# A change to a kernel

A Trainium2 kernel in raw Bass. Each change is traced through the code before it is run; then its result is given, and at the end why.

## The inputs

From the reference program:

~~~python
kernel_name = 'mk_seq_postln_d2_jaxref_r4_ad9d0a'
~~~

The reference program's inputs, by name, type and shape:

~~~text
L0_attn_x: float32 [2, 2048, 256]
L0_attn_ln1_g: float32 [256]
L0_attn_ln1_b: float32 [256]
L0_attn_in_proj_w: float32 [256, 1024]
L0_attn_conv_w: float32 [512, 1, 4]
L0_attn_conv_b: float32 [512]
L0_attn_x_proj_w: float32 [512, 32]
L0_attn_dt_proj_w: float32 [16, 512]
L0_attn_dt_proj_b: float32 [512]
L0_attn_A_log: float32 [512, 16]
L0_attn_D_skip: float32 [512]
L0_attn_out_proj_w: float32 [512, 256]
L0_attn_ln2_g: float32 [256]
L0_attn_ln2_b: float32 [256]
L0_attn_q_w: float32 [256, 256]
L0_attn_k_w: float32 [256, 64]
L0_attn_v_w: float32 [256, 64]
L0_attn_o_w: float32 [256, 256]
L0_attn_ln3_g: float32 [256]
L0_attn_ln3_b: float32 [256]
L0_attn_w1: float32 [256, 1024]
L0_attn_w2: float32 [1024, 256]
L0_attn_w3: float32 [256, 1024]
L0_ffn_centroids: float32 [8, 256]
L0_ffn_ln_g: float32 [256]
L0_ffn_ln_b: float32 [256]
L0_ffn_w1: float32 [8, 256, 1024]
L0_ffn_b1: float32 [8, 1024]
L0_ffn_w2: float32 [8, 1024, 256]
L0_ffn_b2: float32 [8, 256]
L1_attn_alpha: float32 []
L1_attn_Wq: float32 [256, 256]
L1_attn_bq: float32 [256]
L1_attn_Wk: float32 [256, 256]
L1_attn_bk: float32 [256]
L1_attn_Wv: float32 [256, 256]
L1_attn_bv: float32 [256]
L1_attn_W_o: float32 [16, 16, 16]
L1_attn_Wfc: float32 [256, 256]
L1_attn_bfc: float32 [256]
L1_ffn_w1: float32 [256, 1024]
L1_ffn_b1: float32 [1024]
L1_ffn_w2: float32 [1024, 256]
L1_ffn_b2: float32 [256]
~~~

## The kernel

This version passes the check below. Parts that the changes do not touch are left out, as marked.

~~~python
from contextlib import ExitStack
import numpy as np
import concourse.bass as bass
from concourse import mybir
F32 = mybir.dt.float32
BF16 = mybir.dt.bfloat16
I32 = mybir.dt.int32
U32 = mybir.dt.uint32
ALU = mybir.AluOpType
ACT = mybir.ActivationFunctionType
AX = mybir.AxisListType
P = 128
B, L, D = 2, 2048, 256
T = B * L
NT = T // P
TPB = L // P
KD = D // P
CH = 512
TPC = CH // P
NC = T // CH
EPS = 1e-5
DI, DS, DC = 512, 16, 4
ND = DI // P
H, DH = 16, 16
# ... lines 25 to 29 left out
FF = 1024
NF = FF // P
E = 8
CAP = T // E
WA_COLS, WB_COLS = 6144, 8192
class Chain:
    def __init__(self, eng, sem):
        self.eng, self.sem, self.n = eng, sem, 0
    def restart(self):
        self.eng.sem_clear(self.sem)
        self.n = 0
    def post(self, ins):
        ins.then_inc(self.sem, 1)
        self.n += 1
    def join(self):
        self.eng.wait_ge(self.sem, self.n)
# ... lines 46 to 48 left out
class Core:
    def __init__(self, nc, ctx, args, out):
        self.nc, self.ctx, self.a, self.out = nc, ctx, args, out
        sb = self.sb(ctx)
        self.X = sb("X", [P, NT, D], F32)
        self.WA = sb("WA", [P, WA_COLS], F32)
        self.WB = sb("WB", [P, WB_COLS], F32)
        self.ident = sb("ident", [P, P], F32)
        self.identb = sb("identb", [P, P], BF16)
        self.stats = sb("stats", [P, NT, 6], F32)
        self.mean = sb("mean", [P, NT], F32)
        self.rstd = sb("rstd", [P, NT], F32)
        self.lnt = sb("lnt", [P, 3, NT], F32)
        self.slots = sb("slots", [P, NT], U32)
        self.sorted = nc.dram_tensor("sorted", (T, D), F32, kind="Internal").ap()
        self.hidden = nc.dram_tensor("hidden", (T, D), F32, kind="Internal").ap()
        self.PS = ctx.enter_context(nc.psum_tensor("PS", [P, 8, CH], F32))
        self.chain_v = nc.alloc_semaphore("chain_v")
        self.chain_a = nc.alloc_semaphore("chain_a")
        self.first_sem = self.chain_a.num + 1
        self.stage_sems = []
        self.pool_sems = 0
    def sb(self, ctx):
        return lambda name, shape, dt: ctx.enter_context(self.nc.sbuf_tensor(name, shape, dt))
    def sem(self, name):
        self.stage_sems.append(
            self.nc.alloc_semaphore(name, num=self.first_sem + len(self.stage_sems)))
        return self.stage_sems[-1]
    def pool_dma_sem(self, name):
# ... lines 78 to 83 stand in the diff
            self.nc.release_semaphore(s)
        self.stage_sems = []
    def sems(self, stage, names):
        return [self.sem(f"{stage}_{n}") for n in names.split()]
def each_tile(eng, body, n=NT):
    with eng.Fori(0, n // 4) as i:
        for j in range(4):
            body(4 * i + j)
def row_stats(dve, k, tile, rows=None):
    return dve.bn_stats(k.stats[:, tile, :], k.X[:, tile, :] if rows is None else rows)
def tiles_of(first, n):
    return slice(first, first + n) if isinstance(first, int) else bass.ds(first, n)
def variances(dve, k, chain, var_ready, first=0, n=NT):
# ... lines 97 to 105 left out
    dve.scalar_tensor_tensor(out=v, in0=d, scalar=0.25, in1=v, op0=ALU.mult,
                             op1=ALU.add).then_inc(var_ready, 1)
def inverse_roots(dve, k, chain, std_ready, turn, first=0, n=NT):
    dve.wait_ge(std_ready, turn)
    chain(dve.reciprocal(k.rstd[:, tiles_of(first, n)], k.lnt[:, 0, 0:n]))
def finish_norm_dve(dve, k, chain, var_ready, std_ready, turn=1, first=0, n=NT):
    variances(dve, k, chain, var_ready, first, n)
    inverse_roots(dve, k, chain, std_ready, turn, first, n)
def finish_norm_act(act, k, var_ready, std_ready, turn=1, n=NT):
    act.wait_ge(var_ready, turn)
    act.activation(k.lnt[:, 0, 0:n], k.lnt[:, 2, 0:n], ACT.Sqrt).then_inc(std_ready, 1)
def normalised(dve, k, out, tile, rows=None):
    rows = k.X[:, tile, :] if rows is None else rows
    one = tiles_of(tile, 1)
    return dve.tensor_scalar(out, rows, k.mean[:, one], k.rstd[:, one], ALU.subtract, ALU.mult)
def load_weight(eng, dst, src, sem):
    eng.dma_start(dst, src.rearrange("(c p) n -> p c n", p=P)).then_inc(sem, 16)
def load_columns(eng, dst, src, sem):
    eng.dma_start(dst, src.rearrange("(c p) -> p c", p=P), allow_slow_non_contiguous=True)\
        .then_inc(sem, 16)
HALF = 2
MB = ND // HALF
# ... lines 128 to 130 left out
def w_uses():
    order = []
    for c in range(-2, NC + 1):
        for kind, q, n in (("conv", c + 1, ND), ("out", c - 1, TPC // 2), ("bc", c + 1, 1),
                           ("turn", c + 2, KD), ("dt", c + 1, ND), ("xs", c + 2, ND),
                           ("gp", c + 2, ND)):
# ... lines 137 to 141 left out
def stage_mamba(k):
    nc, a, X, PS = k.nc, k.a, k.X, k.PS
    with ExitStack() as ctx:
        sb = k.sb(ctx)
# ... lines 146 to 153 left out
        gb = sb("m_gb", [P, 2, KD], F32)
# ... lines 155 to 161 left out
        sel = sb("m_sel", [96, DS, P], BF16)
# ... lines 163 to 168 left out
        hn = sb("m_hn", [P, TPC, D], F32)
        hT = sb("m_hT", [P, KD, CH], F32)
# ... lines 171 to 186 left out
        use = w_uses()
        def bank(kind, q, m=0):
            return PS[:, 5 + use[kind, q, m] % 3, :]
        def full(eng, kind, q, m=0):
            eng.wait_ge(w_full, use[kind, q, m] + 1)
        def freed(kind, q, m=0):
# ... lines 193 to 200 left out
        with nc.Block() as block:
            @block.sync
            def _(sp):
# ... lines 204 to 236 left out
            def _(pool):
                pool.memset(sel[:, :, :], 0.0).then_inc(sel_zero, 1)
                pool.wait_ge(sel_zero, 1)
                for part in range(3):
                    rows = sel[32 * part:32 * part + 32, :, :]
# ... lines 242 to 588 left out
QB = 4
# ... lines 590 to 597 left out
    scores = [[(i, CH * c, min(CH, P * (i + 1) - CH * c), P * i - CH * c, P * (c == J), 0)
               for i in range(QB * J, QB * J + QB) for c in range(J + 1)] for J in range(NJ)]
# ... lines 600 to 603 left out
    scores, turned = [], []
# ... lines 605 to 618 left out
        scores, turned = causal_windows() if causal else band_windows()
        per = 1 if causal else 2
        rate, lead, build_lead, step = (4.2, 5, 5, 0.5) if causal else (2.0, 6, 6, 0.7)
        told, multiplied, projected, gap = (3, 6, 7, 0.7) if causal else (4.5, 8.5, 10, 0.9)
# ... lines 623 to 628 left out
        acts = []
        for n, (q, _) in enumerate(self.windows):
# ... lines 631 to 633 left out
        at, when, ended, began, reached = float("inf"), [], {}, {}, {}
# ... lines 635 to 654 left out
        need = []
# ... lines 656 to 666 left out
        for b, c, begin in reversed(prepared):
# ... lines 668 to 670 left out
        for kind, way in (("rows", 1), ("out", 1), (None, -1)):
# ... lines 672 to 682 left out
        self.use, self.item, self.source, ready = {}, {}, [], {}
# ... lines 684 to 707 left out
        self.order = [a[1:] for a in sorted(acts, key=lambda a: a[0])]
        self.items = len(self.item)
def stage_attention(k, causal):
    nc, a, X, PS = k.nc, k.a, k.X, k.PS
    nk = KV // 2 if causal else NHP
    tag = "g" if causal else "w"
    plan = Plan(causal)
    order, wins, first, use = plan.order, plan.windows, plan.first, plan.use
    per = 1 if causal else 2
    KRING = 2 * NJ if causal else NJ
    slots = 3 if causal else 4
# ... lines 719 to 721 left out
    with ExitStack() as ctx:
        sb = k.sb(ctx)
        QT = k.WB[0:KM, :].bitcast(BF16).rearrange("p (u h n) -> p u h n", u=QRING, h=NHP)
        o_w = k.WA[:, 0:4 * D].rearrange("p (g n) -> p g n", g=4)
        at = 4 * D
# ... lines 727 to 769 left out
        hT = sb(tag + "_hT", [P, 2, KD, CH], F32)
# ... lines 771 to 781 left out
            return nc.dram_tensor(tag + name, shape, dt, kind="Internal").ap()
# ... lines 783 to 824 left out
        with nc.Block() as block:
# ... lines 826 to 1165 left out
            def _(dve):
# ... lines 1167 to 1189 left out
                for what, *x in order:
# ... lines 1191 to 1197 left out
                    elif what == "parts":
                        q, = x
                        J = block_of(q)[1]
# ... lines 1201 to 1421 left out
def stage_mlp(k, kind):
    nc, a, X, PS = k.nc, k.a, k.X, k.PS
    swiglu, expert, gelu = (kind == x for x in ("swiglu", "expert", "gelu"))
    tag = "f" if gelu else kind[0]
    with ExitStack() as ctx:
        sb = k.sb(ctx)
        def weights(arena, at, c):
            return arena[:, at:at + 2048].rearrange("p (c n) -> p c n", c=c)
# ... lines 1430 to 1445 left out
        hn = sb(tag + "_hn", [P, 2, TPC, D], F32)
        hT = sb(tag + "_hT", [P, 2, KD, CH], F32)
        G = sb(tag + "_G", [P, NF, CH], F32)
        sa = sb(tag + "_sa", [P, 2, CH], F32)
        io = sb(tag + "_io", [P, 2, TPC, D], F32)
# ... lines 1451 to 1454 left out
        w_e, rows_in = ([k.sem(f"{tag}_{n}{u}") for u in range(2)] for n in ("w_e", "rows"))
        stored = k.pool_dma_sem(tag + "_stored") if expert else k.sem(tag + "_stored")
        gathered = [k.pool_dma_sem(f"{tag}_gathered{u}") for u in range(NT // TPC)] \
# ... lines 1458 to 1467 left out
        with nc.Block() as block:
# ... lines 1469 to 1551 left out
            def _(act):
# ... lines 1553 to 1570 left out
                def body(c, it, u, first, last):
                    for f in range(NF):
# ... lines 1573 to 1577 left out
                        else:
                            at = NF * c + f if expert else f
                            act.activation(G[:, f, :], PS[:, f % 2, :],
                                           ACT.Gelu_apprx_tanh if expert else ACT.Gelu,
                                           bias=b1[:, bass.ds(at, 1)]).then_inc(G_ready, 1)
# ... lines 1583 to 1593 left out
            def _(dve):
# ... lines 1595 to 1603 left out
                def rows(c, u):
                    for j in range(TPC):
                        tile = TPC * c + j
                        if swiglu:
                            ins = normalised(dve, k, hn[:, u, j, :], tile)
                        else:
                            ins = dve.tensor_scalar(hn[:, u, j, :], X[:, tile, :], 1.0, None,
                                                    ALU.mult)
                        ins.then_inc(hn_ready, 1)
                def body(c, it, u, first, last):
# ... lines 1614 to 1622 left out
                    for j in range(TPC):
                        tile = TPC * c + j
                        src = PS[:, 6 + j % 2, 0:D]
                        dve.wait_ge(down, TPC * c + j + 9)
                        if swiglu:
                            dve.wait_ge(x_sum, TPC * c + j + 1)
                            ins = dve.tensor_tensor(X[:, tile, :], src, io[:, u, j, :], ALU.add)
                        elif expert:
                            dve.wait_ge(freed, c + 1)
                            ins = dve.tensor_copy(io[:, u, j, :], src)
                        else:
                            ins = dve.tensor_tensor(X[:, tile, :], src, X[:, tile, :], ALU.add)
# ... lines 1635 to 1681 left out
            def _(pe):
                pe.sem_inc(down, 8)
                if not swiglu:
                    pe.wait_ge(b_in, 16 * (4 if expert else 2))
                    pe.wait_ge(ones_set, 1)
# ... lines 1687 to 1689 left out
                if not expert:
                    pe.wait_ge(w_in, 16 * (3 if swiglu else 2))
                def transpose(c, it, u):
                    if expert:
                        pe.wait_ge(rows_in[u], 16 * it + 16)
                    else:
                        pe.wait_ge(hn_ready, TPC * c + TPC)
                    for kd in range(KD):
                        for j in range(TPC):
                            mm = pe.transpose(PS[:, 4 + kd, P * j:P * j + P],
                                              hn[:, u, j, P * kd:P * kd + P], k.ident[:, :])
                        mm.then_inc(hnT, 1)
                def body(c, it, u, first, last):
                    if expert:
                        pe.wait_ge(w_e[u], 32 * it + 32)
                    pe.wait_ge(hT_ready, KD * c + KD)
                    for f in range(NF):
                        pe.wait_ge(G_ready, NF * c + f + 1)
                        if swiglu:
                            pe.wait_ge(silu, NF * c + f + 1)
# ... lines 1710 to 1715 left out
                        mm.then_inc(up, 1)
                    if not last:
                        transpose(c + 1, it if u == 0 else it + 1, 1 - u)
                    pe.wait_ge(G_ready, NF * c + NF + 2)
                    for j in range(TPC):
                        pe.wait_ge(x_out, TPC * c + j + 7)
                        dst = PS[:, 6 + j % 2, 0:D]
                        for f in range(NF):
                            mm = pe.matmul(dst, G[:, f, P * j:P * j + P], w2[u][:, f, :],
                                           start=(f == 0), stop=(f == NF - 1 and swiglu))
                        if not swiglu:
                            mm = pe.matmul(dst, ones_row[:, :], b2[:, c if expert else 0, :],
                                           start=False, stop=True)
                        mm.then_inc(down, 1)
                transpose(0, 0, 0)
# ... lines 1731 to 1752 stand in the diff
        low = sb("r_low", [P, E, NT], F32)
        neg = sb("r_neg", [P, E, NT], F32)
        fold = sb("r_fold", [P, E, NT], F32)
# ... lines 1756 to 1765 stand in the diff
        pick = sb("r_pick", [P, NT], BF16)
        run = sb("r_run", [P, NT], F32)
        reach = sb("r_reach", [P, FAN, NT], BF16)
# ... lines 1769 to 1828 stand in the diff
                                      PS[:, 2, 0:E * NT].rearrange("p (t e) -> p e t", e=E)))
                raw = score[:, :, :].bitcast(U32)
                chain(dve.tensor_scalar(bits[every], raw, 16, None, ALU.logical_shift_right))
                chain(dve.tensor_copy(high[every], bits[every]))
                chain(dve.tensor_scalar(bits[every], raw, 0xFFFF, None, ALU.bitwise_and))
                chain.post(dve.tensor_copy(low[every], bits[every]))
                chain.post(dve.tensor_scalar(neg[every], high[every], 32768.0, None, ALU.is_ge))
# ... lines 1836 to 1838 left out
                chain(dve.tensor_tensor(fold[every], fold[every], neg[every], ALU.mult))
                chain(dve.scalar_tensor_tensor(out=high[every], in0=high[every], scalar=32769.0,
                                               in1=fold[every], op0=ALU.add, op1=ALU.add))
                chain(dve.tensor_scalar(fold[every], low[every], -2.0, 65535.0, ALU.mult, ALU.add))
                chain(dve.tensor_tensor(fold[every], fold[every], neg[every], ALU.mult))
                chain(dve.scalar_tensor_tensor(out=low[every], in0=low[every], scalar=1.0,
                                               in1=fold[every], op0=ALU.add, op1=ALU.add))
# ... lines 1846 to 1896 stand in the diff
                    search(key[:, :])
                    take_above(key[:, :])
                    chain(dve.tensor_scalar(tie[:, :], key[:, :], found, None, ALU.is_equal))
                    chain(dve.tensor_tensor(key[:, :], low[:, e, :], tie[:, :], ALU.mult))
                    search(key[:, :])
# ... lines 1902 to 1973 stand in the diff
        for stage in stages:
            stage(core)
            core.end_stage()
def constants():
    p, q = np.arange(P)[:, None], np.arange(P)[None, :]
    f32 = np.float32
    rotation = f32(1.0) / np.power(f32(10000.0), np.arange(0, DH, 2, dtype=f32) / f32(DH))
# ... lines 1981 to 2006 left out
def kernel(**inputs):
# ... lines 2008 to 2011 left out
    for name, value in {**inputs, **constants()}.items():
# ... lines 2013 to 2015 left out
        args[name] = nc.dram_tensor(f"in_{name}", v.shape, mybir.dt.from_np(v.dtype),
# ... lines 2017 to 2021 left out
~~~

## The check

Each version is built for the chip and then run in the instruction-level simulator with its race detector on. The run must end, and the outputs must be finite and agree with the reference within bounds. A version can fail by a data race, a semaphore race, a deadlock, NaN or inf, wrong values, a read of memory that it has not written, or a refusal by the build. The simulator fills memory that was never written with NaN and refuses most reads of bytes that still belong to an earlier tile.

## Change 1, to the kernel above

~~~diff
--- before.py
+++ after.py
@@ -78,6 +78,8 @@
         self.pool_sems += 1
         return self.nc.alloc_semaphore(name, num=256 - self.pool_sems)
     def end_stage(self):
+        if not self.stage_sems:
+            return
         end = self.first_sem + len(self.stage_sems)
         self.nc.all_engine_barrier(sems_to_clear=range(self.first_sem, end))
         for s in self.stage_sems:
@@ -1731,22 +1733,47 @@
                 chunks(pe, body)
 def stage_swiglu(k):
     stage_mlp(k, "swiglu")
-def stage_experts(k):
-    stage_mlp(k, "expert")
 def stage_final(k):
     stage_mlp(k, "gelu")
 FAN = 15
 STEPS = (4096, 256, 16, 1)
+ASKS = 2 * (len(STEPS) + 1) + 2
+ROWS, COLS = CAP // 32 + 1, 32
+class ExpertPlan:
+    def __init__(self):
+        acts = []
+        for e in range(E):
+            told = ASKS * (e + 1) if e < E - 1 else ASKS * (E - 1) + 1
+            begin, unit = ASKS * (e + 1) + 7.5, ASKS / 17
+            acts += [(told + 2.5, "ids", e), (told + 2.6, "copy", e), (begin, "turn", e)]
+            acts += [(begin + unit * (1 + f), "up", e, f) for f in range(NF)]
+            for j in range(TPC):
+                acts += [(begin + unit * (9 + 2 * j + h), "down", e, j, h) for h in range(2)]
+                acts.append((begin + unit * (10 + 2 * j) + 0.05, "out", e, j))
+        acts += [(g, "ask", g) for g in range(ASKS * (E - 1) + 1)]
+        self.order = [a[1:] for a in sorted(acts, key=lambda a: a[0])]
+        asks = [i for i, a in enumerate(self.order) if a[0] == "ask"]
+        self.between = [self.order[p + 1:q] for p, q in zip([-1] + asks, asks)]
+        self.after = self.order[asks[-1] + 1:]
 def stage_route(k):
     nc, a, X, PS = k.nc, k.a, k.X, k.PS
+    plan = ExpertPlan()
     with ExitStack() as ctx:
         sb = k.sb(ctx)
+        w1, w2 = ([k.WB[:, 4096 * u + at:4096 * u + at + 2048].rearrange("p (c n) -> p c n", c=c)
+                   for u in range(2)] for at, c in ((0, KD), (2048, NF)))
+        G = k.WA[:, 0:NF * CH].rearrange("p (f n) -> p f n", f=NF)
+        XN = sb("r_XN", [P, NT, D], F32)
+        hn = sb("r_hn", [P, 2, TPC, D], F32)
+        hT = sb("r_hT", [P, 2, KD, CH], F32)
+        io = sb("r_io", [P, 2, TPC, D], F32)
         gb = sb("r_gb", [P, 2, KD], F32)
+        b1r = sb("r_b1r", [E * NF, P], F32)
+        b1 = sb("r_b1", [P, E * NF], F32)
+        b2 = sb("r_b2", [P, E, D], F32)
         cent = sb("r_cent", [E, D], F32)
         centT = sb("r_centT", [P, KD, E], F32)
-        hn = sb("r_hn", [P, 2, D], F32)
-        hT = sb("r_hT", [P, 2, KD, P], F32)
-        XN = sb("r_XN", [P, NT, D], F32)
+        sT = sb("r_sT", [E, 2, CH], F32)
         score = sb("r_score", [P, E, NT], F32)
         bits = sb("r_bits", [P, E, NT], U32)
         high = sb("r_high", [P, E, NT], F32)
@@ -1756,10 +1783,9 @@
         grid = sb("r_grid", [P, len(STEPS), FAN], F32)
         before = sb("r_before", [P, P], F32)
         onesb = sb("r_onesb", [P, P], BF16)
+        onesf = sb("r_onesf", [P, P], F32)
         ones = sb("r_ones", [P, NT], F32)
         left = sb("r_left", [P, NT], F32)
-        slot = sb("r_slot", [P, NT], F32)
-        base = sb("r_base", [P, 1], F32)
         key = sb("r_key", [P, NT], F32)
         tie = sb("r_tie", [P, NT], F32)
         sel = sb("r_sel", [P, NT], F32)
@@ -1769,60 +1795,173 @@
         count = sb("r_count", [P, FAN], BF16)
         hit = sb("r_hit", [P, FAN], F32)
         one = sb("r_one", [P, 8], F32)
+        rank_bits = sb("r_rank_bits", [P, 2, NT], U32)
+        rank = sb("r_rank", [P, 2, NT], F32)
+        counting = sb("r_counting", [P, NT], F32)
+        tile_row = sb("r_tile_row", [P, NT], F32)
+        own_row = sb("r_own_row", [P, 1], F32)
+        hot = sb("r_hot", [P, NT, ROWS], BF16)
+        hot_own = sb("r_hot_own", [P, NT, ROWS], BF16)
+        hot_tile = sb("r_hot_tile", [P, NT, ROWS], BF16)
+        hot_col = sb("r_hot_col", [P, NT, COLS], BF16)
+        ids = sb("r_ids", [ROWS, 2, COLS], U32)
+        idx = sb("r_idx", [P, E, TPC], U32)
         need, found, n_hit, total = (one[:, i:i + 1] for i in range(4))
-        (w_in, var_ready, std_ready, c_T, hn_ready, hnT, hT_ready, sc_mm, asked, told,
-         summed, ranked, slots_ready) = k.sems(
-            "r", "w_in var std c_T hn_ready hnT hT_ready sc_mm asked told summed ranked slots")
-        scattered = k.pool_dma_sem("r_scattered")
-        ASKS = 2 * (len(STEPS) + 1) + 1
+        listed = nc.dram_tensor("r_listed", (E, ROWS * COLS), U32, kind="Internal").ap()
+        (w_in, b_in, var_ready, std_ready, small_T, small_out, counted, ones_set, xn, hnT, hT_ready, sc_mm,
+         sc_out, sc_T, asked, told, ranked, hot_done, ids_mm, ids_out, xn_st, up, G_ready, down,
+         x_out, combined, stat, x_norm) = k.sems(
+            "r", "w_in b_in var std small_T small_out counted ones_set xn hnT hT_ready sc_mm "
+            "sc_out sc_T asked told ranked hot ids_mm ids_out xn_st up G_ready down "
+            "x_out combined stat x_norm")
+        w_e, list_st, list_in = ([k.sem(f"r_{n}{u}") for u in range(2)]
+                                 for n in ("w_e", "list_st", "list_in"))
+        h_in = [k.sem(f"r_h_in{c}") for c in range(NC)]
+        gathered, scattered = ([k.pool_dma_sem(f"r_{n}{u}") for u in range(2)]
+                               for n in ("gathered", "scattered"))
+        N_IN = 16 * 8
         with nc.Block() as block:
             @block.sync
             def _(sp):
                 for i, name in enumerate(("L0_ffn_ln_g", "L0_ffn_ln_b")):
                     load_columns(sp, gb[:, i, :], a[name], w_in)
-                for dst, src in ((cent[:, :], "L0_ffn_centroids"), (grid[:, :, :], "c_grid"),
-                                 (before[:, :], "c_before")):
-                    sp.dma_start(dst, a[src]).then_inc(w_in, 16)
+                for dst, src in ((cent[:, :], a["L0_ffn_centroids"]),
+                                 (before[:, :], a["c_before"]),
+                                 (grid[:, :, :], a["c_grid"]),
+                                 (b1r[:, :], a["L0_ffn_b1"].rearrange("e (f p) -> (e f) p", p=P))):
+                    sp.dma_start(dst, src).then_inc(w_in, 16)
+                b2x = a["L0_ffn_b2"].rearrange("(one e) d -> one e d", one=1)
+                for half in range(2):
+                    es = slice(E // 2 * half, E // 2 * half + E // 2)
+                    sp.dma_start(b2[:, es, :], b2x[:, es, :].broadcast_to([P, E // 2, D]))\
+                        .then_inc(w_in, 16)
+                w1x = a["L0_ffn_w1"].rearrange("e (c p) n -> e p c n", p=P)
+                w2x = a["L0_ffn_w2"].rearrange("e (c p) n -> e p c n", p=P)
+                def weights(e):
+                    if e >= 2:
+                        sp.wait_ge(down, TPC * (e - 1))
+                    sp.dma_start(w1[e % 2], w1x[e]).then_inc(w_e[e % 2], 16)
+                    sp.dma_start(w2[e % 2], w2x[e]).then_inc(w_e[e % 2], 16)
+                rows = k.sorted.rearrange("(c j p) d -> c p j d", p=P, j=TPC)
+                for c in range(NC):
+                    sp.wait_ge(xn, TPC * c + TPC)
+                    sp.dma_start(rows[c], XN[:, TPC * c:TPC * c + TPC, :]).then_inc(xn_st, 16)
+                for e in range(2):
+                    weights(e)
+                for e in range(E):
+                    if e >= 2:
+                        weights(e)
+                    sp.wait_ge(ids_out, e + 1)
+                    sp.dma_start(listed[e].rearrange("(a b) -> a b", b=COLS), ids[:, e % 2, :])\
+                        .then_inc(list_st[e % 2], 16)
+                    sp.wait_ge(list_st[e % 2], 16 * (e // 2 + 1))
+                    sp.dma_start(idx[:, e, :],
+                                 listed[e, 1:1 + CAP].rearrange("(p c) -> p c", c=TPC))\
+                        .then_inc(list_in[e % 2], 16)
+                hidden = k.hidden.rearrange("(c j p) d -> c p j d", p=P, j=TPC)
+                for u in range(2):
+                    sp.wait_ge(scattered[u], 16 * TPC * E // 2)
+                for c in range(NC):
+                    sp.dma_start(XN[:, TPC * c:TPC * c + TPC, :], hidden[c]).then_inc(h_in[c], 16)
             @block.gpsimd
             def _(pool):
-                for t in range(NT):
-                    if t == 0:
-                        pool.wait_ge(slots_ready, 1)
-                    pool.indirect_dma_start(
-                        k.sorted, bass.IndirectOffsetOnAxis(ap=k.slots[:, t:t + 1], axis=0),
-                        XN[:, t, :], None).then_inc(scattered, 16)
-                pool.wait_ge(scattered, 16 * NT)
+                def one_hots(e):
+                    pool.wait_ge(ranked, 2 * e + 1)
+                    if e:
+                        pool.wait_ge(ids_mm, e)
+                    pool.tensor_tensor(hot_tile[:, :, :], hot[:, :, :],
+                                       tile_row[:, :].unsqueeze(2).broadcast_to([P, NT, ROWS]),
+                                       ALU.mult).then_inc(hot_done, 1)
+                    pool.tensor_tensor(hot_own[:, :, :], hot[:, :, :],
+                                       own_row[:, :].unsqueeze(2).broadcast_to([P, NT, ROWS]),
+                                       ALU.mult).then_inc(hot_done, 1)
+                def gather(e):
+                    pool.wait_ge(list_in[e % 2], 16 * (e // 2 + 1))
+                    if e >= 2:
+                        pool.wait_ge(hnT, KD * (NC + e - 1))
+                    for c in range(TPC):
+                        pool.indirect_dma_start(
+                            hn[:, e % 2, c, :], None, k.sorted,
+                            bass.IndirectOffsetOnAxis(ap=idx[:, e, c:c + 1], axis=0))\
+                            .then_inc(gathered[e % 2], 16)
+                def scatter(e):
+                    for c in range(TPC):
+                        pool.wait_ge(x_out, TPC * e + c + 1)
+                        pool.indirect_dma_start(
+                            k.hidden, bass.IndirectOffsetOnAxis(ap=idx[:, e, c:c + 1], axis=0),
+                            io[:, e % 2, c, :], None).then_inc(scattered[e % 2], 16)
+                pool.memset(onesf[:, :], 1.0).then_inc(ones_set, 1)
+                pool.wait_ge(xn_st, 16 * NC)
+                for e in range(E):
+                    if e == E - 1:
+                        one_hots(e)
+                        gather(e - 1)
+                    elif e:
+                        gather(e - 1)
+                    if e >= 3:
+                        scatter(e - 3)
+                    if e < E - 1:
+                        one_hots(e)
+                gather(E - 1)
+                for e in range(E - 3, E):
+                    scatter(e)
             @block.scalar
             def _(act):
-                act.sem_inc(hT_ready, 2)
                 finish_norm_act(act, k, var_ready, std_ready)
-                act.wait_ge(w_in, 16 * 5)
-                with act.Fori(0, NT // 2) as it:
-                    for u in range(2):
-                        t = 2 * it + u
-                        act.wait_ge(hnT, t + 3)
-                        act.wait_ge(sc_mm, t + 1)
+                act.wait_ge(w_in, N_IN)
+                for c in range(NC + 1):
+                    if c < NC:
                         for kd in range(KD):
-                            e = act.activation(hT[:, u, kd, :], PS[:, u, P * kd:P * kd + P],
-                                               ACT.Identity, scale=gb[:, 0, kd:kd + 1],
-                                               bias=gb[:, 1, kd:kd + 1])
-                        e.then_inc(hT_ready, 1)
+                            act.wait_ge(hnT, KD * c + kd + 1)
+                            if c >= 2:
+                                act.wait_ge(sc_mm, c - 1)
+                            act.activation(hT[:, c % 2, kd, :], PS[:, 4 + 2 * (c % 2) + kd, :],
+                                           ACT.Identity, scale=gb[:, 0, kd:kd + 1],
+                                           bias=gb[:, 1, kd:kd + 1]).then_inc(hT_ready, 1)
+                    if c:
+                        act.wait_ge(sc_mm, c)
+                        if c >= 3:
+                            act.wait_ge(sc_T, c - 2)
+                        act.activation(sT[:, (c - 1) % 2, :], PS[0:E, (c - 1) % 2, :], ACT.Copy)\
+                            .then_inc(sc_out, 1)
+                act.wait_ge(small_out, 2)
+                for e in range(E):
+                    for kd in range(KD):
+                        act.wait_ge(hnT, KD * (NC + e) + kd + 1)
+                        act.activation(hT[:, e % 2, kd, :], PS[:, 4 + kd, :], ACT.Identity,
+                                       scale=gb[:, 0, kd:kd + 1],
+                                       bias=gb[:, 1, kd:kd + 1]).then_inc(hT_ready, 1)
+                    for f in range(NF):
+                        act.wait_ge(up, NF * e + f + 1)
+                        act.activation(G[:, f, :], PS[:, f % 2, :], ACT.Gelu_apprx_tanh,
+                                       bias=b1[:, NF * e + f:NF * e + f + 1]).then_inc(G_ready, 1)
+                finish_norm_act(act, k, var_ready, std_ready, 2)
+                act.wait_ge(x_norm, 1)
+                for t in range(NT // 2, NT):
+                    act.activation(X[:, t, :], X[:, t, :], ACT.Identity, scale=k.rstd[:, t:t + 1],
+                                   bias=left[:, t:t + 1])
             @block.vector
             def _(dve):
                 chain = Chain(dve, k.chain_v)
                 chain.restart()
                 finish_norm_dve(dve, k, chain, var_ready, std_ready)
-                dve.wait_ge(w_in, 16 * 5)
-                dve.wait_ge(c_T, 1)
-                dve.tensor_copy(centT[:, :, :], PS[:, 6, 0:KD * E].rearrange("p (c e) -> p c e", c=KD))\
-                    .then_inc(c_T, 1)
-                with dve.Fori(0, NT // 2) as it:
-                    for u in range(2):
-                        t = 2 * it + u
-                        dve.wait_ge(hnT, t + 1)
-                        normalised(dve, k, hn[:, u, :], t).then_inc(hn_ready, 1)
-                        normalised(dve, k, XN[:, t, :], t)
-                dve.wait_ge(sc_mm, NT + 2)
+                for t in range(NT):
+                    normalised(dve, k, XN[:, t, :], t).then_inc(xn, 1)
+                    if t == TPC:
+                        dve.wait_ge(w_in, N_IN)
+                        dve.tensor_reduce(total, before[:, :], AX.X, ALU.add).then_inc(counted, 1)
+                        dve.wait_ge(small_T, 3)
+                        dve.tensor_copy(centT[:, :, :], PS[:, 3, 0:KD * E]
+                                        .rearrange("p (c e) -> p c e", c=KD)).then_inc(small_out, 1)
+                        dve.tensor_copy(b1[:, :], PS[:, 3, 64:64 + E * NF]).then_inc(small_out, 1)
+                        dve.tensor_copy(counting[:, :], PS[:, 3, 128:128 + NT])\
+                            .then_inc(small_out, 1)
+                        dve.wait_ge(small_out, 3)
+                        dve.tensor_scalar(tile_row[:, :], counting[:, :], float(P), None, ALU.mult)
+                        dve.wait_ge(counted, 1)
+                        dve.tensor_scalar(own_row[:, :], total, -1.0, float(P - 1), ALU.mult,
+                                          ALU.add)
+                dve.wait_ge(sc_T, NC)
                 every = (slice(None),) * 3
                 chain.restart()
                 chain(dve.tensor_copy(score[every],
@@ -1846,51 +1985,85 @@
                 chain.post(dve.memset(ones[:, :], 1.0))
                 chain.post(dve.memset(onesb[:, :], 1.0))
                 chain.post(dve.memset(left[:, :], 1.0))
-                chain.post(dve.memset(slot[:, :], 0.0))
-                chain.post(dve.memset(base[:, :], -1.0))
                 chain.join()
-                def give_slots(turn):
+                def copy_ids(e):
+                    dve.wait_ge(ids_mm, e + 1)
+                    if e >= 2:
+                        dve.wait_ge(list_st[e % 2], 16 * (e // 2))
+                    dve.tensor_copy(ids[:, e % 2, :], PS[0:ROWS, 3, 256:256 + COLS])\
+                        .then_inc(ids_out, 1)
+                def add_bias(e, j):
+                    dve.wait_ge(down, TPC * e + j + 1)
+                    if e >= 2:
+                        dve.wait_ge(scattered[e % 2], 16 * TPC * (e // 2))
+                    dve.tensor_tensor(io[:, e % 2, j, :], PS[:, 6 + j % 2, 0:D], b2[:, e, :],
+                                      ALU.add).then_inc(x_out, 1)
+                def meanwhile(acts):
+                    for what, *x in acts:
+                        if what == "copy":
+                            copy_ids(*x)
+                        elif what == "out":
+                            add_bias(*x)
+                asks = [0]
+                def ask(ins):
+                    ins.then_inc(asked, 1)
+                    asks[0] += 1
+                    meanwhile(plan.between[asks[0] - 1])
+                    dve.wait_ge(told, asks[0])
+                def search(keys):
+                    chain(dve.memset(found, 1.0))
+                    for i, step in enumerate(STEPS):
+                        chain(dve.scalar_tensor_tensor(
+                            out=reach[:, :, :],
+                            in0=keys.unsqueeze(1).broadcast_to([P, FAN, NT]), scalar=found,
+                            in1=grid[:, i, :].unsqueeze(2).broadcast_to([P, FAN, NT]),
+                            op0=ALU.subtract, op1=ALU.is_ge))
+                        with nc.allow_low_precision(reason="counts up to 32 are exact"):
+                            ask(dve.tensor_reduce(count[:, :], reach[:, :, :], AX.X, ALU.add))
+                        chain(dve.tensor_scalar(hit[:, :], PS[:, 2, 0:FAN], need, None,
+                                                ALU.is_ge))
+                        chain(dve.tensor_reduce(n_hit, hit[:, :], AX.X, ALU.add))
+                        chain(dve.scalar_tensor_tensor(
+                            out=found, in0=n_hit, scalar=float(step), in1=found,
+                            op0=ALU.mult, op1=ALU.add))
+                def take_above(keys):
+                    chain(dve.tensor_scalar(run[:, :], keys, found, None, ALU.is_gt))
+                    chain.post(dve.tensor_tensor(sel[:, :], sel[:, :], run[:, :], ALU.add))
+                    ask(dve.tensor_copy(pick[:, :], run[:, :]))
+                    chain(dve.tensor_reduce(total, PS[:, 2, 32:32 + NT], AX.X, ALU.add))
+                    chain(dve.tensor_tensor(need, need, total, ALU.subtract))
+                def rank_taken(e):
                     chain(dve.tensor_tensor_scan(run[:, :], ones[:, :], sel[:, :], 0.0, ALU.mult,
                                                  ALU.add))
-                    dve.tensor_copy(total, run[:, NT - 1:NT]).then_inc(summed, 1)
-                    dve.wait_ge(ranked, turn)
-                    chain(dve.tensor_copy(n_hit, PS[:, 4, 0:1]))
-                    chain(dve.tensor_scalar(run[:, :], run[:, :], n_hit, base[:, :], ALU.add,
-                                            ALU.add))
-                    chain(dve.tensor_tensor(run[:, :], run[:, :], sel[:, :], ALU.mult))
-                    chain.post(dve.tensor_tensor(slot[:, :], slot[:, :], run[:, :], ALU.add))
+                    ask(dve.tensor_copy(total, run[:, NT - 1:NT]))
                     chain.post(dve.tensor_tensor(left[:, :], left[:, :], sel[:, :], ALU.subtract))
-                    chain.post(dve.tensor_scalar(base[:, :], base[:, :], float(CAP), None, ALU.add))
+                    chain(dve.tensor_copy(n_hit, PS[:, 2, 64:65]))
+                    chain(dve.scalar_tensor_tensor(out=run[:, :], in0=run[:, :], scalar=n_hit,
+                                                   in1=sel[:, :], op0=ALU.add, op1=ALU.mult))
+                    chain(dve.tensor_copy(rank_bits[:, 0, :], run[:, :]))
+                    chain(dve.tensor_scalar(rank_bits[:, 1, :], rank_bits[:, 0, :], 5, None,
+                                            ALU.logical_shift_right))
+                    chain(dve.tensor_copy(rank[:, 0, :], rank_bits[:, 1, :]))
+                    chain.post(dve.scalar_tensor_tensor(
+                        out=rank[:, 1, :], in0=rank[:, 0, :], scalar=-float(COLS), in1=run[:, :],
+                        op0=ALU.mult, op1=ALU.add))
+                    if e:
+                        dve.wait_ge(hot_done, 2 * e)
+                        dve.wait_ge(ids_mm, e)
+                    dve.tensor_tensor(hot[:, :, :],
+                                      rank[:, 0, :].unsqueeze(2).broadcast_to([P, NT, ROWS]),
+                                      counting[:, 0:ROWS].unsqueeze(1)
+                                      .broadcast_to([P, NT, ROWS]), ALU.is_equal)\
+                        .then_inc(ranked, 1)
                     chain.join()
-                with dve.Fori(0, E - 1) as e:
+                    dve.tensor_tensor(hot_col[:, :, :],
+                                      rank[:, 1, :].unsqueeze(2).broadcast_to([P, NT, COLS]),
+                                      counting[:, 0:COLS].unsqueeze(1)
+                                      .broadcast_to([P, NT, COLS]), ALU.is_equal)\
+                        .then_inc(ranked, 1)
+                    dve.wait_ge(ranked, 2 * e + 2)
+                for e in range(E - 1):
                     chain.restart()
-                    asks = [0]
-                    def ask(ins):
-                        ins.then_inc(asked, 1)
-                        asks[0] += 1
-                        dve.wait_ge(told, ASKS * e + asks[0])
-                    def search(keys):
-                        chain(dve.memset(found, 1.0))
-                        for i, step in enumerate(STEPS):
-                            chain(dve.scalar_tensor_tensor(
-                                out=reach[:, :, :],
-                                in0=keys.unsqueeze(1).broadcast_to([P, FAN, NT]), scalar=found,
-                                in1=grid[:, i, :].unsqueeze(2).broadcast_to([P, FAN, NT]),
-                                op0=ALU.subtract, op1=ALU.is_ge))
-                            with nc.allow_low_precision(reason="counts up to 32 are exact"):
-                                ask(dve.tensor_reduce(count[:, :], reach[:, :, :], AX.X, ALU.add))
-                            chain(dve.tensor_scalar(hit[:, :], PS[:, 0, 0:FAN], need, None,
-                                                    ALU.is_ge))
-                            chain(dve.tensor_reduce(n_hit, hit[:, :], AX.X, ALU.add))
-                            chain(dve.scalar_tensor_tensor(
-                                out=found, in0=n_hit, scalar=float(step), in1=found,
-                                op0=ALU.mult, op1=ALU.add))
-                    def take_above(keys):
-                        chain(dve.tensor_scalar(run[:, :], keys, found, None, ALU.is_gt))
-                        chain.post(dve.tensor_tensor(sel[:, :], sel[:, :], run[:, :], ALU.add))
-                        ask(dve.tensor_copy(pick[:, :], run[:, :]))
-                        chain(dve.tensor_reduce(total, PS[:, 1, 0:NT], AX.X, ALU.add))
-                        chain(dve.tensor_tensor(need, need, total, ALU.subtract))
                     chain.post(dve.memset(need, float(CAP)))
                     chain.post(dve.memset(sel[:, :], 0.0))
                     chain(dve.tensor_tensor(key[:, :], high[:, e, :], left[:, :], ALU.mult))
@@ -1902,72 +2075,144 @@
                     take_above(key[:, :])
                     chain(dve.tensor_scalar(tie[:, :], key[:, :], found, None, ALU.is_equal))
                     ask(dve.tensor_copy(pick[:, :], tie[:, :]))
-                    chain(dve.tensor_tensor_scan(run[:, :], ones[:, :], PS[:, 1, 0:NT], 0.0,
+                    chain(dve.tensor_tensor_scan(run[:, :], ones[:, :], PS[:, 2, 32:32 + NT], 0.0,
                                                  ALU.mult, ALU.add))
-                    chain(dve.tensor_tensor(run[:, :], run[:, :], PS[:, 1, 0:NT], ALU.subtract))
-                    chain(dve.tensor_tensor(run[:, :], run[:, :], PS[:, 3, 0:NT], ALU.add))
+                    chain(dve.tensor_tensor(run[:, :], run[:, :], PS[:, 2, 32:32 + NT],
+                                            ALU.subtract))
+                    chain(dve.tensor_tensor(run[:, :], run[:, :], PS[:, 3, 32:32 + NT], ALU.add))
                     chain(dve.tensor_scalar(run[:, :], run[:, :], need, None, ALU.is_lt))
                     chain(dve.tensor_tensor(run[:, :], run[:, :], tie[:, :], ALU.mult))
                     chain(dve.tensor_tensor(sel[:, :], sel[:, :], run[:, :], ALU.add))
-                    give_slots(e + 1)
-                    assert asks[0] == ASKS, asks
+                    rank_taken(e)
+                    assert asks[0] == ASKS * (e + 1), asks
                 chain.restart()
                 chain(dve.tensor_scalar(sel[:, :], left[:, :], 1.0, None, ALU.mult))
-                give_slots(E)
-                dve.tensor_copy(k.slots[:, :], slot[:, :]).then_inc(slots_ready, 1)
+                rank_taken(E - 1)
+                meanwhile(plan.after)
+                for t in range(NT):
+                    dve.wait_ge(h_in[t // TPC], 16)
+                    dve.scalar_tensor_tensor(out=X[:, t, :], in0=X[:, t, :], scalar=2.0,
+                                             in1=XN[:, t, :], op0=ALU.mult, op1=ALU.add)\
+                        .then_inc(combined, 1)
+                    if t:
+                        dve.wait_ge(combined, t)
+                        row_stats(dve, k, t - 1).then_inc(stat, 1)
+                dve.wait_ge(combined, NT)
+                row_stats(dve, k, NT - 1).then_inc(stat, 1)
+                chain.restart()
+                dve.wait_ge(stat, NT)
+                finish_norm_dve(dve, k, chain, var_ready, std_ready, 2)
+                chain(dve.scalar_tensor_tensor(out=left[:, :], in0=k.mean[:, :], scalar=-1.0,
+                                               in1=k.rstd[:, :], op0=ALU.mult, op1=ALU.mult))
+                dve.sem_inc(x_norm, 1)
+                for t in range(NT // 2):
+                    normalised(dve, k, X[:, t, :], t)
             @block.tensor
             def _(pe):
-                pe.sem_inc(hnT, 2)
-                pe.sem_inc(sc_mm, 2)
-                pe.wait_ge(w_in, 16 * 5)
-                for kd in range(KD):
-                    mm = pe.transpose(PS[:, 6, E * kd:E * kd + E], cent[:, P * kd:P * kd + P],
-                                      k.ident[0:E, 0:E])
-                mm.then_inc(c_T, 1)
-                pe.wait_ge(c_T, 2)
-                def turn_rows(t, u):
-                    pe.wait_ge(hn_ready, t + 1)
-                    pe.wait_ge(hT_ready, t + 1)
+                def turn(src, bank):
                     for kd in range(KD):
-                        mm = pe.transpose(PS[:, u, P * kd:P * kd + P],
-                                          hn[:, u, P * kd:P * kd + P], k.ident[:, :])
-                    mm.then_inc(hnT, 1)
-                def scores(t, u):
-                    pe.wait_ge(hT_ready, t + 3)
-                    for kd in range(KD):
-                        mm = pe.matmul(PS[:, 2, bass.ds(E * t, E)], hT[:, u, kd, :],
-                                       centT[:, kd, :], start=(kd == 0), stop=(kd == KD - 1),
-                                       skip_group_check=True)
-                    mm.then_inc(sc_mm, 1)
-                turn_rows(0, 0)
-                with pe.Fori(0, NT // 2 - 1) as it:
-                    for u in range(2):
-                        turn_rows(2 * it + u + 1, 1 - u)
-                        scores(2 * it + u, u)
-                turn_rows(NT - 1, 1)
-                scores(NT - 2, 0)
-                scores(NT - 1, 1)
-                def taken_before(turn):
-                    pe.wait_ge(summed, turn)
-                    pe.matmul(PS[:, 4, 0:1], before[:, :], total, start=True, stop=True)\
-                        .then_inc(ranked, 1)
-                with pe.Fori(0, E - 1) as e:
-                    asks = [0]
-                    def tell(bank, ones_or_before, what):
-                        asks[0] += 1
-                        pe.wait_ge(asked, ASKS * e + asks[0])
-                        pe.matmul(bank, ones_or_before, what, start=True, stop=True)\
-                            .then_inc(told, 1)
-                    for _ in range(2):
-                        for _ in STEPS:
-                            tell(PS[:, 0, 0:FAN], onesb[:, :], count[:, :])
-                        tell(PS[:, 1, 0:NT], onesb[:, :], pick[:, :])
-                    pe.wait_ge(asked, ASKS * e + ASKS)
-                    pe.matmul(PS[:, 1, 0:NT], onesb[:, :], pick[:, :], start=True, stop=True)
-                    pe.matmul(PS[:, 3, 0:NT], before[:, :], tie[:, :], start=True, stop=True)\
-                        .then_inc(told, 1)
-                    taken_before(e + 1)
-                taken_before(E)
+                        for j in range(TPC):
+                            mm = pe.transpose(PS[:, bank + kd, P * j:P * j + P],
+                                              src[:, j, P * kd:P * kd + P], k.ident[:, :])
+                        mm.then_inc(hnT, 1)
+                for c in range(NC + 2):
+                    if c < NC:
+                        pe.wait_ge(xn, TPC * c + TPC)
+                        if c >= 2:
+                            pe.wait_ge(hT_ready, KD * (c - 1))
+                        turn(XN[:, TPC * c:TPC * c + TPC, :], 4 + 2 * (c % 2))
+                    if c == 0:
+                        pe.wait_ge(w_in, N_IN)
+                        for kd in range(KD):
+                            mm = pe.transpose(PS[:, 3, E * kd:E * kd + E],
+                                              cent[:, P * kd:P * kd + P], k.ident[0:E, 0:E])
+                        mm.then_inc(small_T, 1)
+                        pe.transpose(PS[:, 3, 64:64 + E * NF], b1r[:, :],
+                                     k.ident[0:E * NF, 0:E * NF]).then_inc(small_T, 1)
+                        pe.wait_ge(ones_set, 1)
+                        pe.matmul(PS[:, 3, 128:128 + NT], onesf[:, :], before[:, 0:NT],
+                                  start=True, stop=True).then_inc(small_T, 1)
+                        pe.wait_ge(small_out, 3)
+                    if 1 <= c <= NC:
+                        pe.wait_ge(hT_ready, KD * c)
+                        if c >= 3:
+                            pe.wait_ge(sc_out, c - 2)
+                        for kd in range(KD):
+                            mm = pe.matmul(PS[0:E, (c - 1) % 2, :], centT[:, kd, :],
+                                           hT[:, (c - 1) % 2, kd, :], start=(kd == 0),
+                                           stop=(kd == KD - 1))
+                        mm.then_inc(sc_mm, 1)
+                    if c >= 2:
+                        pe.wait_ge(sc_out, c - 1)
+                        for j in range(TPC):
+                            t = TPC * (c - 2) + j
+                            mm = pe.transpose(PS[:, 2, E * t:E * t + E],
+                                              sT[:, c % 2, P * j:P * j + P], k.ident[0:E, 0:E])
+                        mm.then_inc(sc_T, 1)
+                def tell(g):
+                    e, i = divmod(g, ASKS)
+                    if e == E - 1:
+                        i = ASKS - 1
+                    pe.wait_ge(asked, g + 1)
+                    if i == ASKS - 1:
+                        mm = pe.matmul(PS[:, 2, 64:65], before[:, :], total, start=True, stop=True)
+                    elif i in (len(STEPS), 2 * len(STEPS) + 1):
+                        mm = pe.matmul(PS[:, 2, 32:32 + NT], onesb[:, :], pick[:, :], start=True,
+                                       stop=True)
+                    elif i == 2 * len(STEPS) + 2:
+                        pe.matmul(PS[:, 2, 32:32 + NT], onesb[:, :], pick[:, :], start=True,
+                                  stop=True)
+                        mm = pe.matmul(PS[:, 3, 32:32 + NT], before[:, :], tie[:, :], start=True,
+                                       stop=True)
+                    else:
+                        mm = pe.matmul(PS[:, 2, 0:FAN], onesb[:, :], count[:, :], start=True,
+                                       stop=True)
+                    mm.then_inc(told, 1)
+                for what, *x in plan.order:
+                    if what == "ask":
+                        tell(*x)
+                    elif what == "ids":
+                        e, = x
+                        pe.wait_ge(ranked, 2 * e + 2)
+                        pe.wait_ge(hot_done, 2 * e + 2)
+                        if e:
+                            pe.wait_ge(ids_out, e)
+                        for t in range(NT):
+                            for part in (hot_own, hot_tile):
+                                mm = pe.matmul(PS[0:ROWS, 3, 256:256 + COLS], part[:, t, :],
+                                               hot_col[:, t, :],
+                                               start=(t == 0 and part is hot_own),
+                                               stop=(t == NT - 1 and part is hot_tile))
+                        mm.then_inc(ids_mm, 1)
+                    elif what == "turn":
+                        e, = x
+                        pe.wait_ge(gathered[e % 2], 16 * TPC * (e // 2 + 1))
+                        turn(hn[:, e % 2, :, :], 4)
+                    elif what == "up":
+                        e, f = x
+                        if f == 0:
+                            pe.wait_ge(hT_ready, KD * (NC + e + 1))
+                            pe.wait_ge(w_e[e % 2], 32 * (e // 2 + 1))
+                        if e or f >= 2:
+                            pe.wait_ge(G_ready, NF * e + f - 1)
+                        for kd in range(KD):
+                            mm = pe.matmul(PS[:, f % 2, :], w1[e % 2][:, kd, P * f:P * f + P],
+                                           hT[:, e % 2, kd, :], start=(kd == 0),
+                                           stop=(kd == KD - 1))
+                        mm.then_inc(up, 1)
+                    elif what == "down":
+                        e, j, h = x
+                        if j == 0 and h == 0:
+                            pe.wait_ge(G_ready, NF * e + NF)
+                        if h == 0 and (e or j >= 2):
+                            pe.wait_ge(x_out, TPC * e + j - 1)
+                        for f in range(NF // 2 * h, NF // 2 * h + NF // 2):
+                            mm = pe.matmul(PS[:, 6 + j % 2, 0:D], G[:, f, P * j:P * j + P],
+                                           w2[e % 2][:, f, :], start=(f == 0), stop=(f == NF - 1))
+                        if h:
+                            mm.then_inc(down, 1)
+def stage_experts(k):
+    pass
 def program(nc, args, out, stages):
     with ExitStack() as ctx:
         core = Core(nc, ctx, args, out)
~~~

### Trace

1. Diff in order.
   - `end_stage`: returns early when `stage_sems` is empty.
   - `ExpertPlan`: new static order, with ASKS = 12, ROWS = 17, COLS = 32.
   - Buffers: w1/w2 in WB, G in WA; hn, hT, io, b1r, b1, b2, sT, hot arrays, ids, idx, `r_listed`.
   - Semaphores: 28 named, six paired, eight `h_in`, four Pool DMA semaphores.
   - SP: inputs, XN stores to `sorted`, weights, lists, reload of `hidden`.
   - Pool: one-hot products, gathers, scatters.
   - ACT: score chunks, expert hT and G, half of the final norm.
   - DVE: search with interleaved `copy_ids` and `add_bias`, ranks, residual and norm.
   - PE: chunked scores, `tell`, ids, expert matmuls over banks 0 to 7.
   - `stage_experts` becomes `pass`.

2. Space. X is 32 KiB, WA 24, WB 32, small core items about 2. The stage adds XN 32, hn, hT, io and b2 8 each, sT 4, score-shaped arrays 6, hot arrays about 5.2, others under 6. The sum is near 175 KiB against about 208 usable. It fits.

3. Input count. `N_IN = 16 * 8`: two `load_columns`, four in the tuple loop, two b2 halves make eight. `b_in` is never waited on. Closed.

4. Score pipeline, PSUM. `turn(..., 4 + 2 * (c % 2))` uses banks 4,5 or 6,7. At c = 2 PE waits hT_ready 2, so chunk 0 has left. At c = 7 it waits 12, chunks 0 to 5. Score banks (c-1)%2: c = 3 waits sc_out 1, which freed bank 0. sT: ACT at c = 3 waits sc_T 1, the transposes of sT slot 0. hT at c = 2 waits sc_mm 1. Bank 2 receives columns 8t to 8t+7, up to 256, and DVE reads after `sc_T, NC`. Every reuse has its wait.

5. Small transposes and the `onesf` matmul share bank 3 at columns 0..15, 64..127 and 128..159. PE stops at `small_out, 3` and DVE reads only after `small_T, 3`. Does this cycle? DVE waits at t = 4, after posting xn 5; PE needs xn 4, w_in and Pool's `ones_set`. No cycle.

6. Constants. The old route used `before` with base -1 and an inclusive scan, so `before` is strict: column n sums to n, giving counting[n] = n. Row p sums to 127-p, so own_row = p. tile_row reaches 31*128 = 3968, five significant bits; own_row is at most 127. Both are exact in BF16.

7. Rank to list. Inclusive rank 1..512 shifted by 5 gives rows 0..16, remainder columns 0..31. Unselected tokens have run 0 and fall in cell 0; the sum there stays below 2^24 and `listed[e, 1:1 + CAP]` skips it. Ids are t*128+p, matching the store view `(c j p)`. idx[p,c] serves gather and scatter alike, and hT column 128j+p returns as row p of io slot j. Consistent.

8. Search lockstep. Indices 0-3 search, 4 take, 5-8 search, 9 take, 10 tie, 11 rank; `tell` has 4 and 9 as pick, 10 as the pair, 11 as total. Global ask 84 has e = 7 and is forced to 11. Seven rounds give 84, as the assert requires, plus one: 85 entries in `between`. Closed.

9. Is `meanwhile` aligned with PE? For e = 0, ids sits at 14.5 and copy at 14.6, so both lie in between[15]. DVE increments asked to 16, copies after ids_mm 1, then waits told 16; PE issues ids, then tell(15). Middle e = 3: ids at 50.5, same shape. e = 6 gives 86.5, e = 7 gives 87.5, both in `after`.

10. Deadlock at the end? After ask 84, `rank_taken(7)` waits hot_done 14 and ids_mm 7. PE reaches ids(6) at 86.5 after up(5) (80.2 to 85.1) and down(5,0,0) at 85.85. That down waits x_out 19, met by out(4,2) at about 77.4. ids(6) needs ranked 14, hot_done 14 from Pool iteration 6, ids_out 6; ranked 14 and ids_out 6 precede ask 84, and hot_done 14 needs nothing that comes after it. Thus DVE proceeds. Pool then runs one_hots(7) before gather(6), needed only by turn(6) at 91.5. SP's weights(7) waits down 24, from down(5), before list 7 serves turn(7) at 103.5. Closed.

11. DVE waits on scatter: add_bias(4) near 74.6 needs scattered[0] = 128, scatters 0 and 2. Scatter(2) runs in Pool iteration 5 after gather(4), whose list follows ask 63. add_bias(6) near 98.6 needs scatter(4), in iteration 7 after gather(6). add_bias(7) needs scatter(5), after gather(7), whose list and turn(5) are earlier. No cycle.

12. Bank sharing. Bank 3 holds both tie counts at 32 and ids at 256. Could PE write ids while DVE reads ties? ids(e) follows ask 12(e+1)+2, posted after the earlier reads were joined. The next tie write follows index 10, posted after `copy_ids` at index 3; the Trainium skill says VectorE's queue is strict FIFO, and ids itself waits on `ids_out`. Expert banks: up waits G_ready NF*e+f-1, two back; down waits x_out TPC*e+j-1, two back. Turn(e+1) on banks 4,5 follows up(e,0), which waited for ACT. First uses: sc_out 8 and hT_ready 16 were awaited at c = 9 and c = 8.

13. Accumulation in ids: start only at t = 0 on hot_own, then hot_tile adds; no other matmul intervenes in bank 3. The skill's PSUM page warns that a second `first_mm` in a bank clears bits, but the regions sharing banks 2 and 3 are closed groups by then. Good.

14. Buffer reuse. G of e+1 is written after up(e+1), issued after all down(e) (last at begin+11.29 against +12); the skill says matmuls finish in order. hn: gather(e) waits hnT KD*(NC+e-1), turn(e-2). Weights(e) wait down 4(e-1). hot: DVE waits hot_done 2e; hot_col waits ids_mm e; hot_own and hot_tile wait ids_mm e on Pool. ids slots wait list_st. All closed.

15. DMA semaphores. gathered and scattered are waited at full totals; scattered[u] ends at 16*4*4 = 256, the SP wait. XN reload follows those scatters, which follow `xn_st` and the PE reads. h_in has one semaphore per chunk. list_st and list_in are parity pairs serialised by SP. The skill's warning on shared in-flight counts is met, since only totals release.

16. Operand rules. Pool touches SBUF only; each DVE op has at most one PSUM tensor input; PE pairs F32 with F32 and BF16 with BF16; `count` reduction stays inside `allow_low_precision`. Chain clears come after joins: `rank_taken` ends its chain with `chain.join()` before hot_col.

17. Final norm. `combined` and `stat` order the residual and statistics; std_ready turn 2 matches the second ACT sqrt; `left` is joined before `sem_inc(x_norm, 1)`. ACT and DVE then write disjoint halves of X. The factor 2.0 replaces expert code left out, so it cannot be compared line for line; the following stage's needs are likewise unseen.

18. Weighing. No printed line yields a fault. The riskiest access is PE's reuse of bank 3 around `copy_ids`, closed by `pe.wait_ge(ids_out, e)` and by the ask order; next is the tail at ask 84, closed by ids(6) preceding any act that needs DVE work from after ask 84. The residual doubt is the unseen old tail and stage list. Forecast: a pass.

Verdict before the run: it passes the check (chance of passing: 79 in 100).

### Result

The version passed the check. It also gave the right result on a Trainium2 chip.

## Why change 1 passed

A near version failed with a data race:

~~~text
PsumBankConflict: PSUM bank conflict (core 0): PE WRITE(PS) and the earlier DVE READ(PS) both use PSUM bank 3, partitions 0-31, and nothing orders them: the earlier instruction is DVE instruction #3324 and engine PE is only synchronized with DVE instructions through #3322.
Prior Instruction I-26441 : DVE TensorCopy out=[dt.float32@r_one_set+2:[[8, 128], [1, 1]]] in=[dt.float32@PS_set+1536:[[4096, 128], [1, 1]]]  update:S[chain_v]++1
[cut]
~~~

From that version to this one:

~~~diff
--- before.py
+++ after.py
@@ -2038,5 +2038,5 @@
                     ask(dve.tensor_copy(total, run[:, NT - 1:NT]))
                     chain.post(dve.tensor_tensor(left[:, :], left[:, :], sel[:, :], ALU.subtract))
-                    chain(dve.tensor_copy(n_hit, PS[:, 3, 0:1]))
+                    chain(dve.tensor_copy(n_hit, PS[:, 2, 64:65]))
                     chain(dve.scalar_tensor_tensor(out=run[:, :], in0=run[:, :], scalar=n_hit,
                                                    in1=sel[:, :], op0=ALU.add, op1=ALU.mult))
@@ -2156,5 +2156,5 @@
                     pe.wait_ge(asked, g + 1)
                     if i == ASKS - 1:
-                        mm = pe.matmul(PS[:, 3, 0:1], before[:, :], total, start=True, stop=True)
+                        mm = pe.matmul(PS[:, 2, 64:65], before[:, :], total, start=True, stop=True)
                     elif i in (len(STEPS), 2 * len(STEPS) + 1):
                         mm = pe.matmul(PS[:, 2, 32:32 + NT], onesb[:, :], pick[:, :], start=True,
~~~

The tightest place is PSUM bank 3. PE writes expert ids there at columns 256 to 287 (`PS[0:ROWS, 3, 256:256 + COLS]`) while DVE is still searching with other asks. The rank prefix is the last PSUM read of a round's own search: `chain(dve.tensor_copy(n_hit, PS[:, 2, 64:65]))`, issued after the ask that delivers it. In rounds 0 to 6 the next round's asks cover its completion; after ask 84, the last one, no `asked` increment does.

In the near version that read was `PS[:, 3, 0:1]`. The message names it: a DVE TensorCopy into `r_one` from PS offset 1536, which is 3 × 512, bank 3 column 0. It updates only `chain_v`, on which no printed PE line waits. PE was synchronized with DVE only through #3322, two before #3324, so a PE write into bank 3 met an unordered read. The message does not quote the PE write, but the printed lines point to the ids matmul of expert 6. It writes 17 rows, which lie in partitions 0-31, and it stands at 86.5 in the plan, after `tell(84)`, with no further ask before it; the `ranked` count of 14 that it awaits was posted before ask 84.

Here the prefix sits in bank 2. The next bank 2 write by PE is a later `tell`, which waits `asked` for an ask that DVE posts after its `chain` wait on that copy; after ask 84 PE does not write bank 2 again. Bank 3's other DVE reads are ordered by `pe.wait_ge(ids_out, e)` and by later asks. The deciding rule is the skill's PSUM page: semaphore-guard by bank × quadrant, not by address.

The trace in hindsight. The forecast was right. Step 12 decided it for bank 3, through the ask order and `ids_out`; it did not treat the rank prefix read of `PS[:, 2, 64:65]`, the very read the near version had in bank 3. Its sentence "ids(e) follows ask 12(e+1)+2" is false for e = 6 and e = 7: the asks end at 84, so ids(6) and ids(7) follow only that ask, which is where the near version failed. Here the tie reads of round 6 precede ask 83, so the conclusion for this version still holds. Step 2's "others under 6" is also slightly low: the remaining buffers come to about 6.3 KiB, and the stage still fits. Step 16 stands: `before[:, :]` with `tie[:, :]` is F32 with F32, and `onesb` with `pick` or `count` is BF16 with BF16. Step 3's "two `load_columns`, four in the tuple loop, two b2 halves make eight" recounts to 8. Step 17 rested on left-out lines; the pass settles its doubt over the factor 2.0 and the old tail.

To carry over. When small PSUM results are packed into banks shared with interleaved work, check for each engine read that the next write by another engine to the same bank and quadrant waits on something that shows that read complete, such as an increment on the read itself or on a later compute instruction of its engine, whatever the columns.
